# A change to a kernel

A Trainium2 kernel in Tile. Each change is traced through the code before it is run; then its result is given, and at the end why.

## The inputs

From the reference program:

~~~python
kernel_name = 'mk_decoder_preln_d1_seqx_r4_e81e9e'
~~~

The reference program's inputs, by name, type and shape:

~~~text
x: float32 [16, 256, 256]
ctx_1024: float32 [16, 256, 256]
L0_attn_W_qkv: float32 [16, 256, 48]
L0_attn_W_out: float32 [16, 16, 256]
L0_xattn_ifgate_w: float32 [16, 768]
L0_xattn_ifgate_b: float32 [16]
L0_xattn_outnorm_w: float32 [256]
L0_ffn_router_w: float32 [256, 8]
L0_ffn_router_b: float32 [8]
L0_ffn_expert_up: float32 [8, 1024, 256]
L0_ffn_expert_down: float32 [8, 256, 1024]
~~~

## The kernel

This version passes the check below. Parts that the changes do not touch are left out, as marked.

~~~python
import math
from contextlib import ExitStack
import numpy as np
import concourse.bass as bass
import concourse.tile as tile
from concourse import mybir
from concourse.bass_utils import run_bass_kernel_spmd
from concourse.masks import make_identity
from concourse._compat import with_exitstack
F32 = mybir.dt.float32
I32 = mybir.dt.int32
SP, PE, ACT = mybir.EngineType.SP, mybir.EngineType.PE, mybir.EngineType.Activation
AF = mybir.ActivationFunctionType
ALU = mybir.AluOpType
AX = mybir.AxisListType
PSUM = bass.MemoryType.PSUM
P = 128
B, S, D = 16, 256, 256
NA, HA = 16, 16
NQ = NA // 4
NX, HX = 8, 32
E, FF = 8, 1024
SC = S // P
DC = D // P
FC = FF // P
GB = 8
UB = 4
TB = 256
HP = 32
PB = 3
UT = UB * SC
EARLY = 2
SUB = TB // P
REGION = B * S
TOKENS = B * S
ROW = D + E + 1
def halves(u):
    return (2 * u * UB * S - E * (P - 1)) // P + 1
HALF = [halves(1)]
PAIR = [(halves(2) - HALF[0] - E) // 2]
# ... lines 41 to 43 left out
FIRST = HALF[0]
SECOND = FIRST + PAIR[0]
THIRD = SECOND + PAIR[1]
NBLK = THIRD + PAIR[2] + HALF[1]
GAP = 12
UPS = 3
AHEAD = 4
CAP = 15.0
LN_EPS = 1e-5
NORM_EPS = 1e-6
BACKEND_EPS = 5e-5
# ... lines 55 to 70 left out
):
    nc = tc.nc
    const = ctx.enter_context(tc.tile_pool(name="const", bufs=1))
    xpool = ctx.enter_context(tc.tile_pool(name="x", bufs=1))
    dram = ctx.enter_context(tc.tile_pool(name="dram", bufs=1, space=bass.MemoryType.DRAM))
    nc.scalar.preload_act_table_set("natural_log_exp_and_others")
    xs = []
    for g in range(B // GB):
        xg = xpool.tile([P, GB, SC, ROW], F32, tag=f"x{g}", name=f"x{g}")
        xs.append(xg)
    def load(b):
        nc.sync.dma_start(out=xs[b // GB][:, b % GB, :, :D], in_=x[b].rearrange("(c p) d -> p c d", p=P))
    def xtile(b, c):
        return xs[b // GB][:, b % GB, c, :D]
    ident = const.tile([P, P], F32, name="ident")
    make_identity(nc, ident)
    ones = const.tile([P, P], F32, name="ones")
    nc.gpsimd.memset(ones, 1.0)
    earlier = const.tile([P, P], F32, name="earlier")
# ... lines 90 to 92 left out
    mask_a = const.tile([P, SC, P], F32, name="mask_a")
# ... lines 94 to 98 left out
    gain = const.tile([P, D], F32, name="gain")
    wrout_sb = const.tile([P, DC, E], F32, name="wrout_sb")
    brout_sb = const.tile([P, E], F32, name="brout_sb")
    def counted(shape, pattern, base, by_partition, name):
        i = const.tile(shape, I32, name=f"{name}_i")
        nc.gpsimd.iota(i, pattern=pattern, base=base, channel_multiplier=by_partition)
        f = const.tile(shape, F32, name=name)
        nc.gpsimd.tensor_copy(f, i)
        return f
# ... lines 108 to 117 left out
    table = dram.tile([E * REGION + TB, ROW], F32, tag="table", name="table")
    acc = dram.tile([TOKENS + TB, D], F32, tag="acc", name="acc")
    free = const.tile([P, E], F32, name="free")
    nc.vector.tensor_copy(free, regions)
    given = const.tile([P, E], F32, name="given")
    nc.vector.memset(given, 0.0)
    def statistics(b, mv, rstd):
        for c in range(SC):
            st = lstm.tile([P, 6], F32, tag="st", name="st", bufs=4)
            nc.vector.bn_stats(st, xtile(b, c))
            nc.vector.bn_aggr(mv[:, c, :], st)
        nc.vector.tensor_scalar(rstd, mv[:, :, 1], LN_EPS, None, ALU.add)
        nc.scalar.activation(rstd, rstd, AF.Ln)
        nc.scalar.activation(rstd, rstd, AF.Exp, scale=-0.5)
    def normalized(xn, b, mv, rstd, engine=nc.gpsimd):
        for c in range(SC):
            engine.tensor_scalar(
                xn[:, c, :], xtile(b, c), mv[:, c, 0:1], rstd[:, c : c + 1], ALU.subtract, ALU.mult
            )
    def transposed(pool, src):
        ps = pool.tile([P, DC, S], F32, tag="t", name="ps_t")
        for dc in range(DC):
            for c in range(SC):
                nc.tensor.transpose(ps[:, dc, c * P : (c + 1) * P], src(c, dc), ident)
        return ps
    mixers = ExitStack()
    lstm = mixers.enter_context(tc.tile_pool(name="lstm", bufs=2))
    ps_t = ctx.enter_context(tc.tile_pool(name="ps_t", bufs=2, space=PSUM))
    attention = ExitStack()
    ps_p = attention.enter_context(tc.tile_pool(name="ps_p", bufs=3, space=PSUM))
    singles = []
    def bank(shape, name):
        if singles:
            return singles[0].tile(shape, F32, tag="s", name=name)
        ps = ps_p.tile([P, 2, 512], F32, tag="s", name=name)[:, 0, : math.prod(shape[1:])]
        if len(shape) == 3:
            return ps.rearrange("p (a b) -> p a b", a=shape[1])
        if len(shape) == 4:
            return ps.rearrange("p (a b c) -> p a b c", a=shape[1], b=shape[2])
        return ps
    def four(name):
        if singles:
            tiles = [singles[0].tile([P, 3 * P], F32, tag="s", name=name) for _ in range(4)]
            return tiles, [(slice(h, h + 1), t[:, None, :]) for h, t in enumerate(tiles)]
        pairs_ = [ps_p.tile([P, 2, 512], F32, tag="s", name=name)[:, :, : 3 * P] for _ in range(2)]
        return [p[:, h, :] for p in pairs_ for h in range(2)], [
            (slice(2 * j, 2 * j + 2), p) for j, p in enumerate(pairs_)
        ]
    att = attention.enter_context(tc.tile_pool(name="att", bufs=2, side="right"))
    big = attention.enter_context(tc.tile_pool(name="big", bufs=1, side="right"))
    extra = const.tile([P, 1], F32, name="extra")
    nc.vector.tensor_reduce(extra, ident.rearrange("p (g h) -> p g h", h=HP)[:, :, HA], AX.X, ALU.add)
    ks = []
    for i in range(2):
        kt = big.tile([P, NQ, S], F32, tag=f"kt{i}", name=f"kt{i}")
        nc.vector.tensor_copy(kt.rearrange("p q s -> p (q s)"), extra.to_broadcast([P, NQ * S]))
        ks.append(kt)
    wqk_in = lstm.tile([P, DC, 2 * NA * HA], F32, tag="mb", name="wqk_in")
    wv_sb = big.tile([P, DC, NA * HA], F32, tag="wv_sb", name="wv_sb")
    wout_sb = lstm.tile([P, 2, D], F32, tag="xn", name="wout_sb", bufs=3)
# ... lines 178 to 187 left out
    wqk_sb = big.tile([P, DC, NA, 2, HA], F32, tag="wqk_sb", name="wqk_sb")
    for dc in range(DC):
        (nc.scalar.copy if dc == 0 else nc.vector.tensor_copy)(
            wqk_sb[:, dc].rearrange("p n j h -> p j n h"),
            wqk_in[:, dc].rearrange("p (j n h) -> p j n h", j=2, h=HA),
        )
    vs, mxs = [], []
    for i in range(2):
        v = big.tile([P, SC, NA, HP], F32, tag=f"v{i}", name=f"v{i}")
        nc.gpsimd.memset(v, 0.0)
        nc.gpsimd.memset(v[:, :, :, HA : HA + 1], 1.0)
        vs.append(v)
    for i in range(2):
        m = big.tile([P, SC, HP], F32, tag=f"mxs{i}", name=f"mxs{i}")
        nc.gpsimd.memset(m, 0.0)
        mxs.append(m)
    wq = const.tile([P, SC, NA], F32, name="wq")
    def output_sums():
        ps = ps_t.tile([P, D], F32, tag="t", name="ps_wsum")
        for c in range(2):
            nc.tensor.matmul(ps, lhsT=ones, rhs=wout_sb[:, c, :], start=c == 0, stop=c == 1)
        own = const.tile([P, P // NA], F32, name="own")
        nc.vector.tensor_reduce(own, ident.rearrange("p (i l) -> p i l", l=NA), AX.X, ALU.add)
        for c in range(SC):
            wsel = big.tile([P, NA, P // NA], F32, tag="wsel", name="wsel")
            nc.vector.tensor_tensor(
                wsel, ps.rearrange("p (n c i) -> p c n i", n=NA, c=SC)[:, c],
                own[:, None, :].to_broadcast([P, NA, P // NA]), ALU.mult,
            )
            nc.vector.tensor_reduce(wq[:, c, :], wsel, AX.X, ALU.add)
    def step(f, *args):
        return lambda: f(*args)
    seq, quads = {}, {}
    def start1(b):
        mv = lstm.tile([P, SC, 2], F32, tag="mv1", name="mv1")
        rstd = lstm.tile([P, SC], F32, tag="rstd1", name="rstd1")
        statistics(b, mv, rstd)
        xn = lstm.tile([P, SC, D], F32, tag="xn", name="xn", bufs=3)
        normalized(xn, b, mv, rstd, nc.gpsimd if b else nc.vector)
        seq[b] = {"xn": xn}
    def turn1(b):
        xn = seq[b]["xn"]
        ps = transposed(ps_t, lambda c, dc: xn[:, c, dc * P : (dc + 1) * P])
        xnt = att.tile([P, DC, S], F32, tag="xnt", name="xnt", bufs=1)
        nc.scalar.copy(xnt, ps)
        seq[b]["xnt"] = xnt
    def project(b, half):
        xnt = seq[b]["xnt"]
        if half == 0:
            seq[b]["qt"] = att.tile([P, NQ, S], F32, tag="qt", name="qt")
        ps = ps_t.tile([P, 2, S], F32, tag="t", name="ps_qk")
        for i in range(2):
            n = (2 * half + i) * 4
            for dc in range(DC):
# ... lines 242 to 247 left out
                )
        part = slice(2 * half, 2 * half + 2)
        nc.scalar.copy(seq[b]["qt"][:, part, :], ps)
        for h in range(4):
            nc.sync.dma_start(
                out=ks[b % 2][HP * h : HP * h + HA, part, :],
                in_=seq[b]["qt"][HP * h + HA : HP * h + HP, part, :],
            )
    def project_v(b):
        xnt = seq[b]["xnt"]
        ps = ps_t.tile([P, SC, D], F32, tag="t", name="ps_v")
        for c in range(SC):
            for dc in range(DC):
                nc.tensor.matmul(
                    ps[:, c, :], lhsT=xnt[:, dc, c * P : (c + 1) * P], rhs=wv_sb[:, dc, :],
                    start=dc == 0, stop=dc == DC - 1,
                )
        nc.scalar.copy(vs[b % 2][:, :, :, :HA], ps.rearrange("p c (n h) -> p c n h", n=NA))
    def rows(h):
        return slice(HP * h, HP * h + HP)
    def diagonals(p):
        for block in (p[:, :, :P], p[:, :, S:]):
            nc.gpsimd.affine_select(
                out=block, in_=block, compare_op=ALU.is_ge, fill=0.0, base=0,
                pattern=[[0, 4], [1, P]], channel_multiplier=-1,
            )
    def maxima(k):
        b, quad = divmod(k, NQ)
        qt, kt, mx = seq[b]["qt"], ks[b % 2], mxs[k % 2]
        ps = [ps_p.tile([P, 2, 512], F32, tag="s", name="ps_s") for _ in range(2)]
        def channels(h):
            return slice(HP * h, HP * h + HA)
        for h in range(4):
            nc.tensor.matmul(
                ps[h // 2][:, h % 2, P : P + S], lhsT=qt[channels(h), quad, P:], rhs=kt[channels(h), quad, :],
                start=True, stop=True,
            )
        for h in range(4):
            nc.tensor.matmul(
                ps[h // 2][:, h % 2, :P], lhsT=qt[channels(h), quad, :P], rhs=kt[channels(h), quad, :P],
                start=True, stop=True,
            )
        less = att.tile([P, 4, SC, P], F32, tag="less", name="less", bufs=1)
        off = att.tile([P, 4], F32, tag="off", name="off")
        for j, p in enumerate(ps):
            part = slice(2 * j, 2 * j + 2)
            nc.vector.tensor_tensor(
                less[:, part], mask_a[:, None].to_broadcast([P, 2, SC, P]),
                p.rearrange("p h (c k) -> p h c k", c=SC)[:, :, :, :P], ALU.subtract,
            )
            nc.vector.tensor_reduce(off[:, part], p[:, :, P:S], AX.X, ALU.max)
        nc.vector.tensor_reduce(mx[:, :, :4].rearrange("p c h -> p h c"), less, AX.X, ALU.min)
        nc.vector.scalar_tensor_tensor(mx[:, 1, :4], off, -1.0, mx[:, 1, :4], ALU.mult, ALU.min)
        rowed = att.tile([P, SC, HP], F32, tag="rowed", name="rowed")
        nc.vector.transpose(rowed.rearrange("p c i -> p (c i)"), mx.rearrange("p c i -> p (c i)"))
        extras = qt.rearrange("(h r) n s -> r h n s", h=4)[HA, :, quad]
        for b_ in range(P // HP):
            nc.sync.dma_start(
                out=extras.rearrange("h (c s) -> h c s", c=SC)[:, :, HP * b_ : HP * b_ + HP],
                in_=rowed[HP * b_ : HP * b_ + 4],
            )
        quads[k] = {}
    def weights(k):
        b, quad = divmod(k, NQ)
        kt, qt = ks[b % 2], seq[b]["qt"]
        p = att.tile([P, 4, 3 * P], F32, tag="p", name="p", bufs=PB)
        quads[k]["p"] = p
        ps, parts_ = four("ps_st")
        for h in range(4):
            nc.tensor.matmul(
                ps[h][:, :S], lhsT=kt[rows(h), quad, :P], rhs=qt[rows(h), quad, :], start=True, stop=True
            )
        for h in range(4):
            nc.tensor.matmul(
                ps[h][:, S:], lhsT=kt[rows(h), quad, P:], rhs=qt[rows(h), quad, P:], start=True, stop=True
            )
        for part, x_ in parts_:
            nc.scalar.activation(p[:, part, :], x_, AF.Exp, scale=1.0 / math.sqrt(HA))
        diagonals(p)
    def values(k):
        b, quad = divmod(k, NQ)
        p, v = quads[k]["p"], vs[b % 2]
        if quad == 0:
            seq[b]["avt"] = att.tile([P, NQ, S], F32, tag="avt", name="avt", bufs=1)
        pa = ps_t.tile([P, S], F32, tag="t", name="ps_av")
# ... lines 333 to 344 left out
    def by_token(b):
        avt = seq[b]["avt"]
        for c in range(SC):
            ps = ps_t.tile([P, NA, HP], F32, tag="t", name="ps_o")
# ... lines 349 to 353 left out
            rs = att.tile([P, NA], F32, tag="rs", name="rs")
# ... lines 355 to 361 left out
    def reorder(g):
        outs = {}
        def gather(c, h0):
            if h0 == 0:
                outs[c] = lstm.tile([P, P, HA], F32, tag="mb", name="o")
            ps = bank([P, P, 4], "ps_r")
            for h in range(4):
                nc.tensor.transpose(
                    ps[:, :, h], avs[g][:, c, h0 + h, :, :].rearrange("p b n -> p (b n)"), ident
                )
            nc.scalar.copy(outs[c][:, :, h0 : h0 + 4], ps)
        def spread(c, i0, sc):
            ps = bank([P, 4, GB, NA], "ps_x")
            for i in range(4):
                nc.tensor.transpose(
                    ps[:, i].rearrange("p b n -> p (b n)"),
                    outs[c][:, (i0 + i) * NA + sc * 8 :, :][:, :8, :].rearrange("p l h -> p (l h)"),
                    ident,
                )
            at = c * 8 + i0
            dst = xs[g][:, :, sc, :D].rearrange("p b (n i) -> p b n i", i=NA)[:, :, :, at : at + 4]
            nc.vector.tensor_tensor(dst, ps.rearrange("p i b n -> p b n i"), dst, ALU.add)
        gathers = [step(gather, c, h0) for c in range(SC) for h0 in range(0, HA, 4)]
        spreads = [step(spread, c, i0, sc) for c in range(SC) for i0 in (0, 4) for sc in range(SC)]
        return gathers, spreads
    wg = lstm.tile([P, 2 * DC, 2, HP], F32, tag="wg", name="wg", bufs=1)
    nc.gpsimd.memset(wg, 0.0)
    wg_in = lstm.tile([P, 3 * DC, 2 * NX], F32, tag="wg_in", name="wg_in", bufs=1)
# ... lines 390 to 394 left out
    bg = lstm.tile([P, 2], F32, tag="bg", name="bg", bufs=1)
# ... lines 396 to 399 left out
    less_cap = lstm.tile([P, 1], F32, tag="less_cap", name="less_cap", bufs=1)
    nc.gpsimd.memset(less_cap, -CAP)
    sumcol = lstm.tile([P, HP], F32, tag="sumcol", name="sumcol", bufs=1)
# ... lines 403 to 405 left out
    def load2(b):
        cin = lstm.tile([P, SC, D], F32, tag="cin", name="cin", bufs=UB + 2)
        nc.sync.dma_start(out=cin, in_=cx[b].rearrange("(c p) d -> p c d", p=P))
        mix.setdefault(b, {})["cin"] = cin
    def quick(b):
        return nc.vector if b >= GB else nc.gpsimd
    def start2(b):
        mv = lstm.tile([P, SC, 2], F32, tag="mv2", name="mv2")
        rstd = lstm.tile([P, SC], F32, tag="rstd2", name="rstd2")
        statistics(b, mv, rstd)
        xn = lstm.tile([P, SC, D], F32, tag="xn", name="xn2", bufs=3)
        normalized(xn, b, mv, rstd, quick(b))
        mix.setdefault(b, {})["xn"] = xn
    def turn2(b):
        m = mix[b]
        m["qt"] = lstm.tile([P, DC, S], F32, tag="qt2", name="qt2", bufs=UB + 1)
        m["ct"] = lstm.tile([P, DC, S], F32, tag="ct2", name="ct2", bufs=UB + 1)
        ps = transposed(ps_t, lambda c, dc: m["cin"][:, c, dc * P : (dc + 1) * P])
        nc.vector.tensor_copy(m["ct"], ps)
        ps = transposed(ps_t, lambda c, dc: m["xn"][:, c, dc * P : (dc + 1) * P])
        nc.scalar.copy(m["qt"], ps)
    def gates(u):
        pg = ps_t.tile([P, 2, S], F32, tag="t", name="ps_g")
# ... lines 429 to 436 left out
        r = lstm.tile([P, 2, S], F32, tag="r", name="r", bufs=1)
# ... lines 438 to 444 left out
        cs = lstm.tile([P, S], F32, tag="cs", name="cs", bufs=1)
        nc.vector.tensor_tensor_scan(cs, ones[:, :1].to_broadcast([P, S]), nl, 0.0, ALU.mult, ALU.add)
        a = lstm.tile([P, S], F32, tag="a", name="a", bufs=1)
        nc.vector.scalar_tensor_tensor(a, r[:, 0, :], -2.0 * CAP, cs, ALU.mult, ALU.add)
        mm = lstm.tile([P, S], F32, tag="mm", name="mm", bufs=1)
        nc.vector.tensor_tensor_scan(mm, a, a, -3.0e38, ALU.max, ALU.max)
        unit[u] = a, cs, mm
    def gates_out(u):
        a, cs, mm = unit[u]
        scratch = dram.tile([UB, NX, S], F32, tag=f"mm{u}", name=f"mm{u}")
        for j in range(UB):
            nc.sync.dma_start(out=scratch[j], in_=mm[HP * j : HP * j + NX, :])
        nc.vector.tensor_tensor(cs, cs, mm, ALU.subtract)
        unit[u] = a, cs, scratch
    def gates_by_token(u):
        a, cs, scratch = unit[u]
        ps = ps_t.tile([P, 2, SC, P], F32, tag="t", name="ps_g2")
# ... lines 462 to 464 left out
        at = lstm.tile([P, SC, UB, NX], F32, tag="at", name="at")
        em = lstm.tile([P, SC, UB, NX], F32, tag="em", name="em")
        ps = ps.rearrange("p i c (j h) -> p i c j h", h=HP)[:, :, :, :, :NX]
# ... lines 468 to 471 left out
    def maxima2(b):
        mb = lstm.tile([P, NX, S], F32, tag="mb", name="mb")
        nc.sync.dma_start(out=mb, in_=unit[b // UB][2][b % UB].partition_broadcast(P))
        mix[b]["mb"] = mb
        mix[b]["d"], mix[b]["ht"] = {}, {}
    def decay(b, dc):
        at, mb = unit[b // UB][0], mix[b]["mb"]
        d = lstm.tile([P, 4, 3 * P], F32, tag="d", name="d", bufs=PB)
        for h in range(4):
            n = 4 * dc + h
            j = b % UB
            nc.scalar.activation(d[:, h, :S], mb[:, n, :], AF.Exp, bias=at[:, 0, j, n : n + 1], scale=-1.0)
            nc.scalar.activation(d[:, h, S:], mb[:, n, P:], AF.Exp, bias=at[:, 1, j, n : n + 1], scale=-1.0)
        diagonals(d)
        mix[b]["d"][dc] = d
    def scores2(b, dc):
        m, d = mix[b], mix[b]["d"][dc]
        ps, parts_ = four("ps_sc")
# ... lines 490 to 498 left out
        for part, p in parts_:
# ... lines 500 to 502 left out
    def values2(b, dc):
        m = mix[b]
        cin, d = m["cin"], m["d"].pop(dc)
        m["ht"][dc] = lstm.tile([P, 2, S], F32, tag="ht", name="ht", bufs=3)
        ps = ps_t.tile([P, 2, S], F32, tag="t", name="ps_h")
# ... lines 508 to 518 left out
    def finish(b):
        m, ht = mix[b], mix[b]["ht"]
        em = unit[b // UB][1]
        pd = ps_t.tile([P, SC, DC, P], F32, tag="t", name="ps_d")
        ps = ps_t.tile([P, SC, DC, P], F32, tag="t", name="ps_hn")
# ... lines 524 to 529 left out
        den = lstm.tile(shape, F32, tag="den", name="den")
# ... lines 531 to 537 left out
        sq = lstm.tile([P, SC * NX, HX], F32, tag="sq", name="sq", bufs=1)
        nc.scalar.activation(sq, flat, AF.Square)
        g = lstm.tile([P, SC * NX], F32, tag="g", name="g")
# ... lines 541 to 552 left out
    routed = {}
    sent, fetched, added = [], [], []
    def layer3(b):
        u, j = divmod(b, UB)
        if j == 0:
            routed[u] = {
                "mv": lstm.tile([P, UT, 2], F32, tag="mv3", name="mv3"),
                "rstd": lstm.tile([P, UT], F32, tag="rstd3", name="rstd3"),
                "logit": lstm.tile([P, UT, E], F32, tag="logit", name="logit", bufs=1),
            }
        r, part = routed[u], slice(SC * j, SC * j + SC)
# ... lines 564 to 567 left out
        for other in added:
            tc.declare_no_dep(i.ins, other, reason="blocks given out before have none of these tokens")
    def scale3(b):
        u, j = divmod(b, UB)
        r = routed[u]
        for c in range(SC):
            i = SC * j + c
            quick(b).tensor_scalar(
                xtile(b, c), xtile(b, c), r["mv"][:, i, 0:1], r["rstd"][:, i : i + 1], ALU.subtract, ALU.mult
            )
    def turn3(b):
        ps = transposed(ps_t, lambda c, dc: xtile(b, c)[:, dc * P : (dc + 1) * P])
        xt = lstm.tile([P, DC, S], F32, tag="sq", name="xt3", bufs=1)
        nc.scalar.copy(xt, ps)
        routed[b // UB]["xt"] = xt
    def logits(b):
        u, j = divmod(b, UB)
        xt = routed[u]["xt"]
        if j == 0:
            routed[u]["rowed"] = lstm.tile([P, 2, S], F32, tag="r", name="rowed", bufs=1)
        ps = ps_t.tile([P, S], F32, tag="t", name="ps_l")
        part = slice(HP * j, HP * j + E)
# ... lines 590 to 595 left out
    def logits_by_token(u):
        rowed, logit = routed[u]["rowed"], routed[u]["logit"]
        ps = ps_t.tile([P, SC, P], F32, tag="t", name="ps_lt")
        for c in range(SC):
            nc.tensor.transpose(ps[:, c, :], rowed[:, 0, c * P : (c + 1) * P], ident)
        for c in range(SC):
            nc.vector.tensor_tensor(
                logit.rearrange("p (j c) e -> p c j e", c=SC)[:, c],
                ps[:, c, :].rearrange("p (j r) -> p j r", r=HP)[:, :, :E],
                brout_sb[:, None, :].to_broadcast([P, UB, E]), ALU.add,
            )
    def by_tile(t):
        return t[:, :, None].to_broadcast([P, UT, E])
    def by_expert(t):
        return t[:, None, :].to_broadcast([P, UT, E])
    def small(tag, shape=(P, UT, E), bufs=1):
        return lstm.tile(list(shape), F32, tag=tag, name=tag, bufs=bufs)
    def softmax3(u):
        logit = routed[u]["logit"]
        red = small("red", (P, UT))
        nc.vector.tensor_reduce(red, logit, AX.X, ALU.max)
        nc.vector.tensor_tensor(logit, logit, by_tile(red), ALU.subtract)
        nc.scalar.activation(logit, logit, AF.Exp)
    def choose(u):
# ... lines 620 to 625 left out
        chosen = lstm.tile([P, 2, UT, E], F32, tag="chosen", name="chosen", bufs=1)
        left = prob
        for k in range(2):
            red = small("red", (P, UT))
            nc.vector.tensor_reduce(red, left, AX.X, ALU.max)
            largest = small("largest")
            nc.vector.tensor_tensor(largest, left, by_tile(red), ALU.is_equal)
            nc.vector.tensor_tensor(largest, largest, by_expert(falling), ALU.mult)
            red = small("red", (P, UT))
            nc.vector.tensor_reduce(red, largest, AX.X, ALU.max)
            nc.vector.tensor_tensor(chosen[:, k], largest, by_tile(red), ALU.is_equal)
# ... lines 637 to 640 left out
        nc.vector.tensor_tensor(sel, chosen[:, 0], chosen[:, 1], ALU.add)
        g, t0 = divmod(u * UT, GB * SC)
        weight = xs[g].rearrange("p b c r -> p (b c) r")[:, t0 : t0 + UT, D : D + E]
        nc.vector.tensor_tensor(weight, sel, prob, ALU.mult)
        number = small("number", (P, E))
        nc.vector.tensor_reduce(number, sel.rearrange("p t e -> p e t"), AX.X, ALU.add)
        routed[u].update(chosen=chosen, sel=sel, number=number)
    def count(u):
        r = routed[u]
        ps = ps_t.tile([P, UT + 1, E], F32, tag="t", name="ps_n")
        for k in range(UT):
            nc.tensor.matmul(
                ps[:, k:UT, :].rearrange("p t e -> p (t e)"), lhsT=ones if k else earlier,
                rhs=r["sel"][:, : UT - k, :].rearrange("p t e -> p (t e)"), start=k == 0, stop=k == UT - 1,
                skip_group_check=True,
            )
        nc.tensor.matmul(ps[:, UT, :], lhsT=ones, rhs=r["number"], start=True, stop=True, skip_group_check=True)
        slot = small("slot")
        nc.vector.tensor_tensor(slot, ps[:, :UT, :], by_expert(free), ALU.add)
        nc.vector.tensor_tensor(free, free, ps[:, UT, :], ALU.add)
        mine = lstm.tile([P, 2, UT, E], F32, tag="mine", name="mine", bufs=1)
        nc.vector.tensor_tensor(mine, r["chosen"], slot[:, None].to_broadcast([P, 2, UT, E]), ALU.mult)
        placef = small("placef", (P, 2, UT))
        nc.vector.tensor_reduce(placef, mine, AX.X, ALU.add)
        place = lstm.tile([P, 2, UT], I32, tag="place", name="place")
        nc.vector.tensor_copy(place, placef)
        r["place"] = place
    def send(place, row):
        i = nc.gpsimd.indirect_dma_start(
            out=table, out_offset=bass.IndirectOffsetOnAxis(ap=place, axis=0), in_=row, in_offset=None,
            bounds_check=E * REGION - 1, oob_is_err=False,
        )
        for other in sent:
            tc.declare_no_dep(i.ins, other, reason="the slots of any two rows differ")
        for other in fetched:
            tc.declare_no_dep(i.ins, other, reason="blocks given out before have no slot that was still free")
        sent.append(i.ins)
    def send_unit(u, c0, c1):
        g, t0 = divmod(u * UT, GB * SC)
        source = xs[g].rearrange("p b c r -> p (b c) r")
        for i in range(c0, c1):
            for k in range(2):
                send(routed[u]["place"][:, k, i : i + 1], source[:, t0 + i, :])
    plans, blk = {}, {}
    def plan(pool, ids, size, last=False):
        n, name = len(ids), f"p{ids[0]}"
        k = size // P
        def tile_(tag, shape, own=False):
            return pool.tile(list(shape), F32, tag=f"{tag}{name if own else ''}", name=tag, bufs=1)
        def count_over(have, cnt, nt):
            over = tile_("over", (P, E, TOKENS // P))[:, :, :nt]
            nc.vector.tensor_tensor(
                over, cnt[:, :, None].to_broadcast([P, E, nt]),
                thresholds[:, None, :nt].to_broadcast([P, E, nt]), ALU.is_gt,
            )
            nc.vector.tensor_reduce(have, over, AX.X, ALU.add)
        cnt, have = tile_("cnt", (P, E)), tile_("have", (P, E))
        nc.vector.tensor_tensor(cnt, free, regions, ALU.subtract)
        if not last:
            nc.vector.tensor_scalar(cnt, cnt, 0.5 - P, None, ALU.add)
        count_over(have, cnt, TOKENS // P)
        nc.vector.tensor_tensor(have, have, given, ALU.subtract)
        if k > 1:
            nc.vector.tensor_scalar(cnt, have, 0.5 - k, float(P) / k, ALU.add, ALU.mult)
            count_over(have, cnt, TOKENS // size)
        end, begin = tile_("end", (P, E)), tile_("begin", (P, E))
        nc.vector.tensor_tensor_scan(end, ones[:, :1].to_broadcast([P, E]), have, 0.0, ALU.mult, ALU.add)
        nc.vector.tensor_tensor(begin, end, have, ALU.subtract)
        shape = [P, n, E]
        one, tmp = tile_("one", shape, True), tile_("tmp", shape, True)
        at = blocks[:, :n, None].to_broadcast(shape)
        nc.vector.tensor_tensor(one, at, begin[:, None, :].to_broadcast(shape), ALU.is_ge)
        nc.vector.tensor_tensor(tmp, at, end[:, None, :].to_broadcast(shape), ALU.is_lt)
        nc.vector.tensor_tensor(one, one, tmp, ALU.mult)
        origin = tile_("origin", (P, E))
        nc.vector.scalar_tensor_tensor(origin, begin, -float(k), given, ALU.mult, ALU.add)
        nc.vector.scalar_tensor_tensor(origin, origin, float(P), regions, ALU.mult, ALU.add)
        which = tile_("which", (P, 2, n), True)
        nc.vector.tensor_tensor(tmp, one, falling[:, None, :].to_broadcast(shape), ALU.mult)
        nc.vector.tensor_reduce(which[:, 0, :], tmp, AX.X, ALU.add)
        nc.vector.tensor_tensor(tmp, one, origin[:, None, :].to_broadcast(shape), ALU.mult)
        nc.vector.tensor_reduce(which[:, 1, :], tmp, AX.X, ALU.add)
        nc.vector.scalar_tensor_tensor(which[:, 1, :], blocks[:, :n], float(size), which[:, 1, :], ALU.mult, ALU.add)
        if last:
            used = tile_("used", (P, n))
            nc.vector.tensor_reduce(used, one, AX.X, ALU.add)
            nc.vector.tensor_scalar(which[:, 1, :], which[:, 1, :], -float(E * REGION), None, ALU.add)
            nc.vector.tensor_tensor(which[:, 1, :], which[:, 1, :], used, ALU.mult)
            nc.vector.tensor_scalar(which[:, 1, :], which[:, 1, :], float(E * REGION), None, ALU.add)
        nc.vector.tensor_scalar(which[:, 0, :], which[:, 0, :], -1.0, float(E), ALU.mult, ALU.add)
        nc.vector.tensor_scalar(which[:, 0, :], which[:, 0, :], float(E - 1), None, ALU.min)
        whichi = pool.tile([P, 2, n], I32, tag=f"whichi{name}", name="whichi", bufs=1)
        nc.vector.tensor_copy(whichi, which)
        if not last:
            nc.vector.tensor_scalar(end, end, float(n), None, ALU.min)
            nc.vector.tensor_scalar(begin, begin, float(n), None, ALU.min)
            nc.vector.tensor_tensor(end, end, begin, ALU.subtract)
            nc.vector.scalar_tensor_tensor(given, end, float(k), given, ALU.mult, ALU.add)
        for i, b in enumerate(ids):
            plans[b] = one[:, i : i + 1, :], whichi[:1, :, i : i + 1], len(sent)
            blk[b] = {"n": k}
    def mixing(group, slow):
# ... lines 743 to 745 left out
        def pause(n):
            return [None] * (n if slow else 0)
        first = [step(load2, b) for b in range(b0, ready)] + [step(start2, b0)]
        for b in range(b0, ready):
            if b + 1 < ready:
                first.append(step(start2, b + 1))
            first.append(step(turn2, b))
        first += [step(gates, u), None, None] + pause(4) + [step(gates_out, u), step(gates_by_token, u), None]
        first += [step(maxima2, b0)] + pause(2)
        units = [[(b, dc) for b in range(v * UB, (v + 1) * UB) for dc in range(DC)] for v in (u, u + 1)]
        gap = [(None, None)] * (GAP if slow else 0)
        halves = units[0] + gap + units[1]
        n, n0 = len(halves), len(units[0]) + len(gap)
        second = {
            0: [(load2, ready), (start2, ready)],
# ... lines 761 to 765 left out
        }
        if slow:
            second = {
                0: [(load2, ready)],
# ... lines 770 to 774 left out
                10: [(turn2, ready + 1), (start2, ready + 2)],
                11: [(turn2, ready + 2), (start2, ready + 3)],
                12: [(turn2, ready + 3)],
                17: [(gates, u + 1)],
            }
        second[n0 - 1] = [(gates_out, u + 1), (gates_by_token, u + 1)]
        end = [(4, finish), (2, values2)] if slow else [(2, values2), (3, finish)]
        lags = ((1, scores2), *end, (5, layer3), (7, scale3), (8, turn3), (9, logits))
        rest, outgoing, part = [], [], 0
        for i in range(n + 16):
            if i < n and halves[i][0] is not None:
                b, dc = halves[i]
                rest.append(step(decay, b, dc))
                if dc == DC - 1 and b + 1 < b1 and b + 1 != ready:
                    rest.append(step(maxima2, b + 1))
            for lag, f in lags:
                if not 0 <= i - lag < n or halves[i - lag][0] is None:
                    continue
                b, dc = halves[i - lag]
                if f in (scores2, values2):
                    rest.append(step(f, b, dc))
                elif dc == DC - 1:
                    rest.append(step(f, b))
                    if f is logits and (b + 1) % UB == 0:
                        v = b // UB
                        rest += pause(1) + [step(logits_by_token, v), step(softmax3, v)] + pause(1)
                        rest += [step(choose, v)] + pause(2) + [step(count, v)] + pause(1)
                        outgoing = [step(send_unit, v, c, c + 1) for c in range(UT)]
            for _ in range(min(2, len(outgoing))):
                rest.append(outgoing.pop(0))
                if not outgoing:
                    rest += [step(f, *args) for f, *args in plans_of[v]]
                    part = part or len(rest)
            rest += [step(*x) for x in second.get(i, [])]
            if i == n0 - 1:
                rest.append(step(maxima2, ready))
        return first, rest[:part], rest[part:]
    avs = {}
    def attend_next(k):
        b, quad = divmod(k, NQ)
        if k < B * NQ:
            maxima(k)
        if b + 1 < B:
            if quad == 0:
                turn1(b + 1)
            elif quad < NQ - 1:
                project(b + 1, quad - 1)
        if 0 <= k - 2 < B * NQ:
            weights(k - 2)
        if 0 <= k - 4 < B * NQ:
            done, part = divmod(k - 4, NQ)
            if done % GB == 0 and part == 0:
                avs[done // GB] = big.tile([P, SC, HA, GB, NA], F32, tag="av", name="av")
            values(k - 4)
        if b + 1 < B and quad == NQ - 1:
            project_v(b + 1)
        if 0 <= k - 4 < B * NQ and part == NQ - 1:
            by_token(done)
        if quad == NQ - 2 and b + 2 < B:
            start1(b + 2)
    for b in range(2):
# ... lines 836 to 838 left out
        project(0, i)
    project_v(0)
    output_sums()
    nc.vector.tensor_scalar(gain, gain, 1.0, None, ALU.add)
    k0 = GB * NQ + 4
    last = B * NQ + 4
    def take(steps):
        f = steps.pop(0)
        if f is not None:
            f()
    def take_evenly(steps, done, total):
        while steps and (all_steps - len(steps)) * total < all_steps * done:
            take(steps)
    for k in range(k0):
        attend_next(k)
    tail = NBLK - THIRD
    pairs = [THIRD + (2 * i + 1) * tail // (2 * PAIR[2]) for i in range(PAIR[2])]
    rests = [i for i in range(THIRD, NBLK) if i not in pairs]
    late = []
    plans_of = [
        [(lambda: plan(lstm, list(range(FIRST)), P),)],
        [(lambda: plan(moe, list(range(FIRST, SECOND)), TB),)],
        [(lambda: plan(moe, list(range(SECOND, THIRD)), TB),), (lambda: make_pads(),)],
        [
            (lambda: send_pads(),), (lambda: plan(moe, pairs, TB),), (lambda: plan(moe, rests, P, True),),
            (lambda: make_room(),),
        ],
    ]
    gathers, spreads = reorder(0)
    first, rest, end = mixing(0, False)
    steps, kept = gathers + spreads + first + rest, end
    all_steps = len(steps)
    for k in range(k0, last):
        attend_next(k)
        take_evenly(steps, k + 1 - k0, last - k0 - EARLY)
    gathers, spreads = reorder(1)
# ... lines 875 to 877 left out
    singles.append(ctx.enter_context(tc.tile_pool(name="ps_s", bufs=6, space=PSUM)))
    moe = ctx.enter_context(tc.tile_pool(name="moe", bufs=2, side="right", reuse_waits="tile"))
    unused = []
    def make_pads():
        pad = moe.tile([P, SUB, ROW], F32, tag="pad", name="pad", bufs=1)
        unused.append(pad)
        nc.gpsimd.memset(pad, 0.0)
        nc.vector.tensor_scalar(pad[:, :, D + E], numbers[:, :, 0], float(TOKENS), None, ALU.add)
        i = nc.sync.dma_start(out=acc[TOKENS:].rearrange("(c p) d -> p c d", p=P), in_=pad[:, :, :D])
        for other in added:
            tc.declare_no_dep(i.ins, other, reason="full blocks have no unused slots")
        i = nc.sync.dma_start(out=table[E * REGION :].rearrange("(c p) d -> p c d", p=P), in_=pad)
        for other in sent + fetched:
            tc.declare_no_dep(i.ins, other, reason="these rows are behind all regions")
    def send_pads():
        ends = moe.tile([P, E], F32, tag="ends", name="ends", bufs=1)
        nc.vector.tensor_scalar(ends, regions, float(REGION), None, ALU.add)
        padf = moe.tile([P, E], F32, tag="padf", name="padf", bufs=1)
        nc.vector.tensor_tensor(padf, numbers[:, 0, :], free, ALU.add)
        beyond = moe.tile([P, E], F32, tag="beyond", name="beyond", bufs=1)
        nc.vector.tensor_tensor(beyond, padf, ends, ALU.is_ge)
        nc.vector.scalar_tensor_tensor(padf, beyond, 1e6, padf, ALU.mult, ALU.add)
        padi = moe.tile([P, E], I32, tag="padi", name="padi", bufs=1)
        nc.vector.tensor_copy(padi, padf)
        for e in range(E):
            send(padi[:, e : e + 1], unused[0][:, 0, :])
    def load_rows(i):
        n = blk[i]["n"]
        s = nc.values_load(plans[i][1][:, 1], engines=[SP], min_val=0, max_val=E * REGION)
        r = moe.tile([P, SUB, ROW], F32, tag="rows", name="rows")
        f = nc.sync.dma_start(out=r[:, :n], in_=table[bass.ds(s, n * P)].rearrange("(c p) d -> p c d", p=P))
        for other in sent[plans[i][2] :]:
            tc.declare_no_dep(f.ins, other, reason="the block's slots were taken when it was given out")
        fetched.append(f.ins)
        blk[i]["r"] = r
    def load_up(i):
        e = nc.values_load(plans[i][1][:, 0], engines=[SP], min_val=0, max_val=E - 1)
        pool = late[0] if i >= THIRD else moe
        up = pool.tile([P, DC, FF], F32, tag="up", name="up", bufs=UPS if pool is moe else AHEAD + 1)
        nc.sync.dma_start(out=up, in_=wup[bass.ds(e, 1)].rearrange("o p c f -> p (o c) f"))
        blk[i].update(up=up, e=e)
    def load_down(i):
        pool = late[0] if i >= THIRD else moe
        down = pool.tile([P, FC, D], F32, tag="down", name="down")
        nc.sync.dma_start(out=down, in_=wdown[bass.ds(blk[i]["e"], 1)].rearrange("o p c d -> p (o c) d"))
        blk[i]["down"] = down
    def turn_block(i):
        m = blk[i]
        n, r = m["n"], m["r"]
        ps = ps_t.tile([P, DC, n * P], F32, tag="t", name="ps_r")
        for dc in range(DC):
            for c in range(n):
                nc.tensor.transpose(ps[:, dc, c * P : (c + 1) * P], r[:, c, dc * P : (dc + 1) * P], ident)
        xt = moe.tile([P, DC, TB], F32, tag="xt", name="xt")
        nc.vector.tensor_copy(xt[:, :, : n * P], ps)
        w = moe.tile([P, SUB, E], F32, tag="w", name="w", bufs=1)
        nc.vector.tensor_tensor(w[:, :n], r[:, :n, D : D + E], plans[i][0].to_broadcast([P, n, E]), ALU.mult)
        wt = moe.tile([P, SUB], F32, tag="wt", name="wt", bufs=6)
        nc.vector.tensor_reduce(wt[:, :n], w[:, :n], AX.X, ALU.add)
        to = moe.tile([P, SUB], I32, tag="to", name="to", bufs=6)
        nc.vector.tensor_copy(to[:, :n], r[:, :n, D + E])
        h = moe.tile([P, FC * TB], F32, tag="h", name="h")
        m.update(xt=xt, wt=wt, to=to, h=h[:, : FC * n * P].rearrange("p (f t) -> p f t", f=FC))
    def up_part(i, part, direct):
        m = blk[i]
        t = m["n"] * P
        k = 2 * TB // t
        ps = bank([P, k, t], "ps_u")
        for j in range(k):
            f = part * k + j
            for dc in range(DC):
                nc.tensor.matmul(
                    ps[:, j, :], lhsT=m["up"][:, dc, f * P : (f + 1) * P], rhs=m["xt"][:, dc, :t],
                    start=dc == 0, stop=dc == DC - 1,
                )
        h = m["h"][:, part * k : (part + 1) * k, :]
        if direct:
            nc.scalar.activation(h, ps, AF.Gelu)
        else:
            nc.vector.tensor_copy(h, ps)
    def gelu_block(i):
        h = blk[i]["h"].rearrange("p f t -> p (f t)")
        nc.scalar.activation(h, h, AF.Gelu)
    def down_part(i, c):
        m = blk[i]
        ps = bank([P, D], "ps_d")
        for f in range(FC):
            nc.tensor.matmul(
                ps, lhsT=m["h"][:, f, c * P : (c + 1) * P], rhs=m["down"][:, f, :], start=f == 0, stop=f == FC - 1
            )
        y = moe.tile([P, D], F32, tag="y", name="y", bufs=4)
        nc.vector.tensor_scalar(y, ps, m["wt"][:, c : c + 1], None, ALU.mult)
        a = nc.gpsimd.indirect_dma_start(
            out=acc, out_offset=bass.IndirectOffsetOnAxis(ap=m["to"][:, c : c + 1], axis=0),
            in_=y, in_offset=None, bounds_check=TOKENS + TB - 1, oob_is_err=True, compute_op=ALU.add,
        )
        if c:
            tc.declare_no_dep(a.ins, added[-1], reason="the tokens of an expert's slots differ")
        added.append(a.ins)
    def make_room():
        mixers.close()
        late.append(ctx.enter_context(tc.tile_pool(name="late", bufs=AHEAD + 1, reuse_waits="tile")))
    first, rest, end = mixing(1, True)
    start = spreads + first
    begin = []
    while kept or start:
        begin += start[:1] + kept[:1]
        start, kept = start[1:], kept[1:]
    parts = [(0, FIRST - 6, begin), (FIRST - 6, SECOND - 3, rest), (SECOND - 3, THIRD - 3, end)]
    def size(i0, i1):
        return sum(1 if i < FIRST else 2 for i in range(i0, i1))
    with tc.manual_schedule(engines={PE, ACT, SP}):
        for i in range(2):
            load_rows(i)
            load_up(i)
        load_down(0)
        for _ in range(2 * (len(spreads) + 3)):
            take(parts[0][2])
        turn_block(0)
        ups = downs = THIRD
        for i in range(NBLK + 1):
            direct = i >= THIRD - 2
            work = []
            if i + 2 < NBLK:
                load_rows(i + 2)
            if i + 2 >= THIRD:
                while ups < min(i + AHEAD + 1, NBLK):
                    load_up(ups)
                    ups += 1
                while downs < min(i + AHEAD, NBLK):
                    load_down(downs)
                    downs += 1
            if i - 1 >= 0 and not blk[i - 1].get("direct"):
                gelu_block(i - 1)
                if i < THIRD - 2:
                    nc.scalar.preload_act_table_set("natural_log_exp_and_others")
            if i < NBLK:
                blk[i]["direct"] = direct
                work += [step(up_part, i, part, direct) for part in range(2 * blk[i]["n"])]
            if i + 2 < THIRD:
                work.append(step(load_up, i + 2))
            if i + 1 < NBLK:
                work.append(step(turn_block, i + 1))
            if i >= 1:
                work += [step(down_part, i - 1, c) for c in range(blk[i - 1]["n"])]
            i0, i1, steps = next((x for x in parts if x[0] <= i < x[1]), (0, 1, []))
            if i == i0:
                all_steps = len(steps)
            for j, f in enumerate(work):
                f()
                if j:
                    over = size(i0, i) * len(work) + size(i, i + 1) * (j + 1)
                    take_evenly(steps, over, size(i0, i1) * len(work))
            if i + 1 < THIRD:
                load_down(i + 1)
    nc.sync.dma_start(out=out.rearrange("b s d -> (b s) d"), in_=acc[:TOKENS])
def kernel(
    x, ctx_1024, L0_attn_W_qkv, L0_attn_W_out, L0_xattn_ifgate_w, L0_xattn_ifgate_b, L0_xattn_outnorm_w,
    L0_ffn_router_w, L0_ffn_router_b, L0_ffn_expert_up, L0_ffn_expert_down,
):
    import concourse.bacc as bacc
    wqkv = np.asarray(L0_attn_W_qkv).reshape(NA, DC, P, 3, HA).transpose(2, 1, 3, 0, 4)
    wgate = np.asarray(L0_xattn_ifgate_w).reshape(2 * NX, 3 * DC, P).transpose(2, 1, 0)
# ... lines 1041 to 1055 left out
    arrays = {f"in_{k}": np.ascontiguousarray(v) for k, v in arrays.items()}
    nc = bacc.Bacc("TRN2", target_bir_lowering=False, num_devices=1)
    args = [
        nc.dram_tensor(k, v.shape, mybir.dt.from_np(v.dtype), kind="ExternalInput").ap() for k, v in arrays.items()
    ]
    args.append(nc.dram_tensor("out_x", (B, S, D), F32, kind="ExternalOutput").ap())
    with tile.TileContext(nc) as tc:
        decoder_layer(tc, *args)
    r = run_bass_kernel_spmd(nc, [arrays], core_ids=[0])
    return r.results[0]["out_x"]
~~~

## The check

Each version is built for the chip and then run in the instruction-level simulator with its race detector on. The run must end, and the outputs must be finite and agree with the reference within bounds. A version can fail by a data race, a semaphore race, a deadlock, NaN or inf, wrong values, a read of memory that it has not written, or a refusal by the build. The simulator fills memory that was never written with NaN and refuses most reads of bytes that still belong to an earlier tile. Tile gives a tile its slot at its first write; tiles of one tag take their slots in the order in which the code first writes them, while other ready work may be reordered; a deadlock over slots is found when the kernel is built. The race detector takes semaphore waits and drains, with what follows from them, as order. Queue order serves between TensorE's matmuls and transposes, except in the row-tile case below; on another engine it does not order a compute instruction's write after an earlier compute instruction's read, whatever the distance. It also counts as data races, when nothing orders them, two engines on one PSUM bank and 32-partition quadrant, reads included; two matmuls from different row tiles of one tiling mode into one bank and quadrant; and two Pool instructions in which different Q7 cores both read or both write the same 16 partitions, the cores being counted from each operand's start partition. A wait on an engine's compute instruction covers its earlier compute instructions. Most reads of SBUF or PSUM bytes last written under another tensor's name are refused, padding included.

## Change 1, to the kernel above

~~~diff
--- before.py
+++ after.py
@@ -218,6 +218,7 @@
     def step(f, *args):
         return lambda: f(*args)
     seq, quads = {}, {}
+    pace = [None]
     def start1(b):
         mv = lstm.tile([P, SC, 2], F32, tag="mv1", name="mv1")
         rstd = lstm.tile([P, SC], F32, tag="rstd1", name="rstd1")
@@ -267,10 +268,11 @@
         return slice(HP * h, HP * h + HP)
     def diagonals(p):
         for block in (p[:, :, :P], p[:, :, S:]):
-            nc.gpsimd.affine_select(
+            i = nc.gpsimd.affine_select(
                 out=block, in_=block, compare_op=ALU.is_ge, fill=0.0, base=0,
                 pattern=[[0, 4], [1, P]], channel_multiplier=-1,
             )
+        pace[0] = i.ins
     def maxima(k):
         b, quad = divmod(k, NQ)
         qt, kt, mx = seq[b]["qt"], ks[b % 2], mxs[k % 2]
@@ -670,17 +672,20 @@
             out=table, out_offset=bass.IndirectOffsetOnAxis(ap=place, axis=0), in_=row, in_offset=None,
             bounds_check=E * REGION - 1, oob_is_err=False,
         )
+        if pace[0] is not None:
+            tc.add_manual_dep(
+                i.ins, pace[0].name, mybir.DependencyInfo(mybir.DependencyClass.Sync, mybir.DependencyReason.DATA),
+                reason="rows go to the table one by one",
+            )
         for other in sent:
             tc.declare_no_dep(i.ins, other, reason="the slots of any two rows differ")
         for other in fetched:
             tc.declare_no_dep(i.ins, other, reason="blocks given out before have no slot that was still free")
         sent.append(i.ins)
-    def send_unit(u, c0, c1):
+    def send_tile(u, i, k):
         g, t0 = divmod(u * UT, GB * SC)
         source = xs[g].rearrange("p b c r -> p (b c) r")
-        for i in range(c0, c1):
-            for k in range(2):
-                send(routed[u]["place"][:, k, i : i + 1], source[:, t0 + i, :])
+        send(routed[u]["place"][:, k, i : i + 1], source[:, t0 + i, :])
     plans, blk = {}, {}
     def plan(pool, ids, size, last=False):
         n, name = len(ids), f"p{ids[0]}"
@@ -778,10 +783,13 @@
                 17: [(gates, u + 1)],
             }
         second[n0 - 1] = [(gates_out, u + 1), (gates_by_token, u + 1)]
-        end = [(4, finish), (2, values2)] if slow else [(2, values2), (3, finish)]
-        lags = ((1, scores2), *end, (5, layer3), (7, scale3), (8, turn3), (9, logits))
-        rest, outgoing, part = [], [], 0
+        if slow:
+            lags = (1, scores2), (4, finish), (2, values2), (5, layer3), (7, scale3), (8, turn3), (9, logits)
+        else:
+            lags = (1, scores2), (2, values2), (3, finish), (4, layer3), (5, scale3), (6, turn3), (6, logits)
+        rest, outgoing, part, v = [], [], 0, u
         for i in range(n + 16):
+            at, waiting = len(rest), len(outgoing)
             if i < n and halves[i][0] is not None:
                 b, dc = halves[i]
                 rest.append(step(decay, b, dc))
@@ -799,16 +807,24 @@
                         v = b // UB
                         rest += pause(1) + [step(logits_by_token, v), step(softmax3, v)] + pause(1)
                         rest += [step(choose, v)] + pause(2) + [step(count, v)] + pause(1)
-                        outgoing = [step(send_unit, v, c, c + 1) for c in range(UT)]
-            for _ in range(min(2, len(outgoing))):
-                rest.append(outgoing.pop(0))
-                if not outgoing:
-                    rest += [step(f, *args) for f, *args in plans_of[v]]
-                    part = part or len(rest)
+                        outgoing = [step(send_tile, v, c, k) for c in range(UT) for k in range(2)]
             rest += [step(*x) for x in second.get(i, [])]
             if i == n0 - 1:
                 rest.append(step(maxima2, ready))
-        return first, rest[:part], rest[part:]
+            now, some = rest[at:], min(3 if slow else 4 if v == u else 0, waiting)
+            del rest[at:]
+            for j in range(some):
+                rest += now[j * len(now) // some : (j + 1) * len(now) // some] + [outgoing.pop(0)]
+            if not some:
+                rest += now
+            elif not outgoing:
+                rest += [step(f, *args) for f, *args in plans_of[v]]
+                if slow:
+                    part = part or len(rest)
+            if not slow and i == n + n // 2 - 1:
+                part = len(rest)
+        late_rows = [] if slow else outgoing + [step(f, *args) for f, *args in plans_of[v]]
+        return first, rest[:part], rest[part:], late_rows
     avs = {}
     def attend_next(k):
         b, quad = divmod(k, NQ)
@@ -860,12 +876,12 @@
         [(lambda: plan(moe, list(range(FIRST, SECOND)), TB),)],
         [(lambda: plan(moe, list(range(SECOND, THIRD)), TB),), (lambda: make_pads(),)],
         [
-            (lambda: send_pads(),), (lambda: plan(moe, pairs, TB),), (lambda: plan(moe, rests, P, True),),
+            (lambda: place_pads(),), *[(lambda e: send_pad(e), e) for e in range(E)], (lambda: plan(moe, pairs, TB),), (lambda: plan(moe, rests, P, True),),
             (lambda: make_room(),),
         ],
     ]
     gathers, spreads = reorder(0)
-    first, rest, end = mixing(0, False)
+    first, rest, end, late_rows = mixing(0, False)
     steps, kept = gathers + spreads + first + rest, end
     all_steps = len(steps)
     for k in range(k0, last):
@@ -889,7 +905,7 @@
         i = nc.sync.dma_start(out=table[E * REGION :].rearrange("(c p) d -> p c d", p=P), in_=pad)
         for other in sent + fetched:
             tc.declare_no_dep(i.ins, other, reason="these rows are behind all regions")
-    def send_pads():
+    def place_pads():
         ends = moe.tile([P, E], F32, tag="ends", name="ends", bufs=1)
         nc.vector.tensor_scalar(ends, regions, float(REGION), None, ALU.add)
         padf = moe.tile([P, E], F32, tag="padf", name="padf", bufs=1)
@@ -899,8 +915,9 @@
         nc.vector.scalar_tensor_tensor(padf, beyond, 1e6, padf, ALU.mult, ALU.add)
         padi = moe.tile([P, E], I32, tag="padi", name="padi", bufs=1)
         nc.vector.tensor_copy(padi, padf)
-        for e in range(E):
-            send(padi[:, e : e + 1], unused[0][:, 0, :])
+        unused.append(padi)
+    def send_pad(e):
+        send(unused[1][:, e : e + 1], unused[0][:, 0, :])
     def load_rows(i):
         n = blk[i]["n"]
         s = nc.values_load(plans[i][1][:, 1], engines=[SP], min_val=0, max_val=E * REGION)
@@ -954,7 +971,7 @@
         if direct:
             nc.scalar.activation(h, ps, AF.Gelu)
         else:
-            nc.vector.tensor_copy(h, ps)
+            pace[0] = nc.vector.tensor_copy(h, ps).ins
     def gelu_block(i):
         h = blk[i]["h"].rearrange("p f t -> p (f t)")
         nc.scalar.activation(h, h, AF.Gelu)
@@ -966,7 +983,7 @@
                 ps, lhsT=m["h"][:, f, c * P : (c + 1) * P], rhs=m["down"][:, f, :], start=f == 0, stop=f == FC - 1
             )
         y = moe.tile([P, D], F32, tag="y", name="y", bufs=4)
-        nc.vector.tensor_scalar(y, ps, m["wt"][:, c : c + 1], None, ALU.mult)
+        pace[0] = nc.vector.tensor_scalar(y, ps, m["wt"][:, c : c + 1], None, ALU.mult).ins
         a = nc.gpsimd.indirect_dma_start(
             out=acc, out_offset=bass.IndirectOffsetOnAxis(ap=m["to"][:, c : c + 1], axis=0),
             in_=y, in_offset=None, bounds_check=TOKENS + TB - 1, oob_is_err=True, compute_op=ALU.add,
@@ -977,7 +994,7 @@
     def make_room():
         mixers.close()
         late.append(ctx.enter_context(tc.tile_pool(name="late", bufs=AHEAD + 1, reuse_waits="tile")))
-    first, rest, end = mixing(1, True)
+    first, rest, end, _ = mixing(1, True)
     start = spreads + first
     begin = []
     while kept or start:
@@ -1028,6 +1045,8 @@
                 if j:
                     over = size(i0, i) * len(work) + size(i, i + 1) * (j + 1)
                     take_evenly(steps, over, size(i0, i1) * len(work))
+                if i >= FIRST - 6 and late_rows:
+                    take(late_rows)
             if i + 1 < THIRD:
                 load_down(i + 1)
     nc.sync.dma_start(out=out.rearrange("b s d -> (b s) d"), in_=acc[:TOKENS])
~~~

### Trace

1. The hunks, in order.
- `pace = [None]`: a Python cell, no memory.
- `diagonals`: keeps the second `affine_select` as `pace[0]`.
- `send`: adds a Sync edge through `tc.add_manual_dep(i.ins, pace[0].name, ...)`; `send_unit` becomes `send_tile(u, i, k)`, one row DMA per step. It touches `table`, `place`, `xs`.
- `mixing`: new lags when not slow, a new rate and interleaving of sends, a new `part`, and a fourth result `late_rows`. It touches tags `sq`, `r`, `logit`, `place` and `mb`.
- `plans_of[3]`: `send_pads` splits into `place_pads` and eight `send_pad(e)`; `unused` gains `padi`.
- `up_part`, `down_part`: keep a Vector instruction as `pace[0]`.
- Block loop: `take(late_rows)` from `i >= FIRST - 6`.

2. Constants. `halves(1)` = (2048 - 1016)//128 + 1 = 9, so `FIRST` = 9. `halves(2)` = 3080//128 + 1 = 25, `PAIR[0]` = (25 - 9 - 8)//2 = 4, `SECOND` = 13. `UT` = 8, so one unit has 16 sends, the same number as the old 8 steps of two.

3. Direction of the manual edge. Could a send be made a predecessor of something already traced, closing a cycle? The second argument is a name, and `pace[0]` is always traced before the send. If the send waits for it, the edge points back in trace order like every data dependence. The neighbouring helper that queues later instructions behind one of the kernel's also adds its edge from the later instruction to the earlier one, which is the same reading. The targets are `affine_select`, `tensor_copy` and `tensor_scalar` results, each with `.ins`. No operand changes.

4. Can the paced instruction wait for the send? `y` has four slots, freed by accumulate DMAs traced earlier. `h` waits for earlier blocks, and PSUM tag `s` for earlier tiles of the blocks, of `spread` and of `scores2`. `d` and `p` have three slots, freed by matmuls. None is freed by a send traced later, and PE, ACT and SP under `manual_schedule` keep trace order. No cycle forms.

5. `mixing(0, False)` by hand. `n0` = 8, `n` = 16, no gap; `u` is set in left-out lines, and `plans_of`, indexed from 0, fits u = 0. `logits(3)` uses half 7, so i = 13: `waiting` was 0 there, `some` = 0, and `now` is appended whole. At i = 14, 15, 16, 17 four sends each go out, then `plans_of[0]`. `now[j*len//some:(j+1)*len//some]` covers `now` exactly, in order.
`logits(7)` uses half 15, so i = 21: `v` = 1 and `outgoing` has 16. Afterwards `v == u` is false, so no send goes out. `part` is set at i = 23, when every lag has ended (15 + 6 = 21). Thus `kept` is empty, unit 1 is counted before the attention ends, and `late_rows` = 16 sends and one plan, with `v` = 1.

6. Is plan 0 traced before `load_rows(0)`? It lies in `rest[:part]`, which goes into `steps`. At k = `last - 1`, `done` exceeds `total`, so `take_evenly` empties `steps`. It is.

7. Tag `sq` (one slot) with the new lags. `finish` is at odd half + 3, an even i; `turn3` and `logits` are both at odd half + 6, an odd i, `turn3` first. `xt` is read by `logits` right after, before the next `finish`. The tiles no longer interleave at all.

8. Tag `r` (one slot). `rowed` of unit 0 is now first written at i = 1 + 6 = 7 instead of 10. Does `gates(1)` come between `rowed` and its readers? `second[n0 - 1]` = `second[7]` holds `gates_out` and `gates_by_token` for unit 1 and nothing else, and they need `unit[u]`, which `gates` sets. So `gates(1)` is at i <= 6, although its line is left out. Its printed last use of `r` is in `a`; `gates_out` reads only `a`, `cs`, `mm`. `rowed` 0 ends at i = 13 and `rowed` 1 starts at 9 + 6 = 15. The order of slots is sound.

9. Tag `logit`. `layer3(4)` calls `tile()` at i = 13, before `logits_by_token(0)` in the same trip. A slot is given at first write, and the printed first write is in `logits_by_token(1)` at i = 21, after `choose(0)`. Lines of `layer3` are left out; the old lags had the same overlap (14 against 16).

10. `late_rows` in the block loop. For i = 3 `work` has two `up_part` (`n` = 1), `load_up`, `turn_block` and one `down_part`: five. Steps i = 3, 4, 5 take 15; the 17th, the plan, is taken at i = 6 after the second item. `load_rows(9)` comes at i = 7 and needs `plans[9]`: it exists. `moe` was opened before the loop.

11. Does `free` still hold only units 0 and 1 when that late plan reads it? If `count(2)` ran first, blocks would be given out whose rows were not sent. `rest` of group 1 runs over i = 3 to 9, size 8. At the late plan 17/40 of it has been taken. `count(2)` stands at trip 16, with the six send trips 17 to 22 behind it. Before it come roughly 47 steps from decay to logits, some 14 from `second` and the pauses; behind it roughly 26 steps. That puts it near 70 percent, well past 42. `free` is right.

12. `plans[b]` records `len(sent)`: 32 after both units, and `load_rows(9)` waives only `sent[32:]`. It keeps its dependence on unit 1's rows. The late sends waive the fetches of blocks 0 to 8, which are full from unit 0, so slots are disjoint and the waiver holds. Plans still run in order 0, 1, 2, 3, so `given` is consistent.

13. `place` has two slots: unit 2 takes unit 0's, unit 3 takes unit 1's, and `count(3)` falls in the last part, long after i = 6. `xs[0]` is not written after `scale3` and `choose`. `make_room` closes `lstm` after unit 3's plan, hence after all readers. Those accesses are tracked.

14. Slow group. Unit 2: sends three at a time, trips 17 to 22 (five threes and one), then the plan and `part`. Unit 3: `logits` at 20 + 7 + 9 = 36, sends at 37 to 42, within `range(44)`; no trip is missing. `make_pads` appends `pad` as `unused[0]` in unit 2's plan; `place_pads` appends `padi` as `unused[1]` and is listed before the `send_pad` steps. The lambda binds `e` through its argument.

15. Pool reads of DMA data and completion. The Trainium skill, on the DMA engines, says a queue does not order two DMAs and only the completion semaphore does. Sends to distinct slots need no such order, and fetches of sent rows keep their waits (step 12).

16. Weighing. No fault was met. The riskiest new access is `load_rows(9)` reading rows sent by `late_rows`; it is closed by the plan being taken at i = 6 and by `sent[plans[i][2] :]` waiving only later sends. The residue is the left-out lines and the builder's handling of the Sync edge. The forecast is that the version passes.

Verdict before the run: it passes the check (chance of passing: 82 in 100).

### Result

The version passed the check. It also gave the right result on a Trainium2 chip.

## Why change 1 passed

A near version deadlocked:

~~~text
DeadlockException: Deadlock detected!
Tile sq_7519 (needed by I-7520, InstActivation from kernel.py::541) is waiting for a slot of tag 'sq' (without tag= or offset=, a tile's tag is its name) of pool 'lstm' (bufs=1); all of that tag's slots are held by xt3_7453.
Tile ps_l_7563 (needed by I-7564, InstMatmult from kernel.py::593) is waiting for a slot of tag 't' of pool 'ps_t' (bufs=2); all of that tag's slots are held by ps_h_7530, ps_hn_7506.
If the tiles on a line above must be live at the same time, raise bufs= for their tag or give some of them another tag.
  line 1082, in kernel: with tile.TileContext(nc) as tc:
~~~

From that version to this one (the hunks that bear on the fault; 7 others are left out):

~~~diff
--- before.py
+++ after.py
@@ -785,8 +785,8 @@
         second[n0 - 1] = [(gates_out, u + 1), (gates_by_token, u + 1)]
         if slow:
-            lags = (1, scores2), (4, finish), (2, values2), (5, layer3), (6, scale3), (7, turn3), (8, logits)
+            lags = (1, scores2), (4, finish), (2, values2), (5, layer3), (7, scale3), (8, turn3), (9, logits)
         else:
             lags = (1, scores2), (2, values2), (3, finish), (4, layer3), (5, scale3), (6, turn3), (6, logits)
-        rest, outgoing, part = [], [], 0
+        rest, outgoing, part, v = [], [], 0, u
         for i in range(n + 16):
             at, waiting = len(rest), len(outgoing)
~~~

The easiest place to break is tag `sq`: `finish` writes `sq` and `turn3` writes `xt3` in its single slot, freed when `logits` has read `xt3`.

The rule is the message's: all slots of a tag may not be held by tiles whose release waits for the tile that needs one. The near version's slow line had `(7, turn3), (8, logits)`. The last half of a sequence is odd, so `turn3` fell in an even trip, and in the next, odd trip `(4, finish)` came before `logits`. `sq` then waited for `xt3`; its reader `logits` needed `ps_l`; both `t` slots were held by `ps_h` and by `ps_hn`, which belongs to the waiting `finish`. That `ps_hn_7506` precedes `ps_h_7530` fits the slow order, `finish` before `values2`. Why `ps_h` stayed held is likely ACT order behind the stuck Square; those lines are left out.

This version keeps the earlier kernel's `(8, turn3), (9, logits)` when slow: `finish` and then `turn3` in an odd trip, `logits` in the even one, and `GAP = 12` keeps the parity. When not slow, `(6, turn3), (6, logits)` share an odd trip and `(3, finish)` falls in even ones.

The trace in hindsight. Step 7 decided the one-slot tag `sq`, but only for the group that is not slow; there its count holds: `finish` in even trips, `turn3` and `logits` together in odd ones. The slow order, where the near version deadlocked, was never traced: step 14 checks only sends and pads. The reasons are therefore incomplete. Step 8 infers the place of `gates(1)`, whose line is left out, step 9 rests on the printed part of `layer3`, and the 70 percent of step 11 is an estimate. The pass settles that the build finds no slot cycle, that the Sync edge is accepted, and that late rows reach the blocks correctly.

To carry over. When pipeline lags change, list for every schedule variant the trace order of the writers and last readers of each one-slot tag, and follow which PSUM slots the last reader needs; a lag's parity can put another writer between them.
